# A change to a kernel

A Trainium2 kernel in raw Bass. Each change is traced through the code before it is run; then its result is given, and at the end why.

## The kernel

This version passes the check below. Parts that the changes do not touch are left out, as marked.

~~~python
from contextlib import ExitStack
import numpy as np
import concourse.bass as bass
from concourse import mybir
F32 = mybir.dt.float32
BF16 = mybir.dt.bfloat16
I32 = mybir.dt.int32
U32 = mybir.dt.uint32
ALU = mybir.AluOpType
ACT = mybir.ActivationFunctionType
AX_X = mybir.AxisListType.X
P = 128
S = 512
CH = S // P
H = 128
HEADS = 4
HD = H // HEADS
LAYERS = 3
FFN = 512
FB = FFN // P
VOCAB = 64
GRAMS = (3, 4, 5, 6, 7, 8)
NG = len(GRAMS)
HASHES = 25000
E = 8
EH = 256
EB = EH // P
DONE = 1 << 20
LATER_GATHERS = (7.05, 12.5, 21.34, 22.17, 59.24, 65.47, 86.1, 94.55, 101.98, 104.91, 113.22, 119.36)
SETUP_AT = {
    "pool sums": (31.5, 33, 34.5, 36),
    "pool rest": (39, 40),
    "dve front": (4, 7, 10, 13, 16, 19, 22, 25, 28, 31, 34),
    "dve middle": (38,),
    "dve back": (40, 41, 42),
    "dve layer1": (46, 50),
    "dve layer2": (60, 64),
}
FIRST_GATHERS = ((-15, -13.75, -12.5, -11.25, -10, -8.75, -7.5, -6.25, -5, -3.75, -2.5, -1.25), (-15, -13.75, -12.5, -11.25, -10, -8.75, -7.5, -6.25, -5, -3.75, -2.5, -1.25), (-15, -13.75, -12.5, -11.25, -10, -8.75, -7.5, -6.25, -5, -3.75, -2.5, -1.25), (-15, -13.75, -12.5, -11.25, -10, -8.75, -7.5, -6.25, -5, -3.75, -2.5, -1.25))
NEXT_GATHERS = ((30, 32.6, 35.2, 37.8, 40.4, 43, 45.6, 48.2, 50.8, 53.4, 56, 58.6), (30, 32.6, 35.2, 37.8, 40.4, 43, 45.6, 48.2, 50.8, 53.4, 56, 58.6), (30, 32.6, 35.2, 37.8, 40.4, 43, 45.6, 48.2, 50.8, 53.4, 56, 58.6), (30, 32.6, 35.2, 37.8, 40.4, 43, 45.6, 48.2, 50.8, 53.4, 56, 58.6))
LAGS = ((0.09, 11.97), (28.45, 40.29))
EARLY = ((-28.98, -2.51), (18.9, 32.82))
FIRST_UNIT = {
    "turn": (12.4, 18.4, 36.45, 56.1), "up": (15.8, 27, 44.4, 56.2), "down": (22.9, 32.4, 49.6),
    "up_weights": (9.9, 10, 31, 51.4), "copy_T": (11.4, 20.4, 37.4, 52.8), "relu": (16.4, 27.9, 48.4, 53),
    "normed": (7.4, 17.4, 31.4, 51), "biased": (16.4, 30, 45.9), "result": (24.4, 36.4, 50.9),
    "rows": (31.9, 43.8, 58.4)}
CLOSING = ((2.87, 3.04), (0.35, 0.57))
AT = {
    "pool rstd1": ((-145.21, 1.48, 0.25), (32.6, 0.79, 0.07), (-145.21, 1.48, 0.25), (32.6, 0.79, 0.07)),
    "pool rstd2": ((1.21, 3.35, 0.76), (2.66, 0.99, 0.49), (1.21, 3.35, 0.76), (2.66, 0.99, 0.49)),
    "act norm1_T": ((0.42, 1.94, -0.3), (1.29, 0, 3.24), (0.42, 1.94, -0.3), (1.29, 0, 3.24)),
    "act v": ((8.03, 5.59, 6.42), (5.29, 5.53, 6.08), (8.03, 5.59, 6.42), (5.29, 5.53, 6.08)),
    "act qkT": ((-12.08, 10.24, 7.54), (8.14, 11.51, 6.74), (-12.08, 10.24, 7.54), (8.14, 11.51, 6.74)),
    "act sq": ((19.47, 14.9, 15.77), (16.27, 16, 14.51), (19.47, 14.9, 15.77), (16.27, 16, 14.51)),
    "act ss1": ((27.41, 25.96, 26.16), (29.39, 27.01, 25.36), (27.41, 25.96, 26.16), (29.39, 27.01, 25.36)),
    "act xn2": ((0, 1.45, 0.68), (-131.63, -51.05, -27.12), (0, 1.45, 0.68), (-131.63, -51.05, -27.12)),
    "act norm2_T": ((-29.12, -39.86, -90.47), (2.18, 1.53, 1.85), (-29.12, -39.86, -90.47), (2.18, 1.53, 1.85)),
    "act gelu0": ((6.59, 7.37, 5.81), (6.54, 8.32, 4.78), (6.59, 7.37, 5.81), (6.54, 8.32, 4.78)),
    "act gelu1": ((-133.13, 4.16, -52.43), (-152.48, -86, 3.65), (-133.13, 4.16, -52.43), (-152.48, -86, 3.65)),
    "act ss2": ((11.78, 9.41, 96.5), (11.66, 10.23, 26.39), (11.78, 9.41, 96.5), (11.66, 10.23, 26.39)),
# ... lines 62 to 109 left out
FIRST_AT = {
# ... lines 111 to 158 left out
    "dve mom0": ((49.01,), (50.98,), (49.01,), (50.98,)),
    "dve x0": ((55.73,), (61.84,), (55.73,), (61.84,)),
    "dve row": ((3.29,), (3.34,), (3.29,), (3.34,)),
    "dve rn": ((18.99,), (12.1,), (18.99,), (12.1,)),
    "dve pick": ((45.26,), (46.24,), (45.26,), (46.24,)),
    "dve slot": ((62.46,), (66.06,), (62.46,), (66.06,)),
    "pe accT": ((23.67,), (25.55,), (23.67,), (25.55,)),
    "pe h0": ((40.43,), (42.85,), (40.43,), (42.85,)),
    "pe rT": ((23.68,), (32.7,), (23.68,), (32.7,)),
    "pe logits": ((43.09,), (43.68,), (43.09,), (43.68,)),
    "pe places": ((59.05,), (59.99,), (59.05,), (59.99,)),
}
TILE = 512
TC = TILE // P
SETS = 4
EARLY_ROUNDS = 2
SUB = 256
SC = SUB // P
EPS = 1e-5
ROW = H + 4
NORMS = 2 * LAYERS
OWN = NORMS - 1
APART = 0.35
WIDE = H + 1
LT_COLS = 4 * H + WIDE + FFN + FB * WIDE
EXPERT_COLS = EH + EB * H + EB + H
def columns(widths):
    at, out = 0, {}
    for name, width in widths:
        out[name] = slice(at, at + width)
        at += width
    return out, at
CONST, CONST_COLS = columns([
# ... lines 192 to 195 left out
PARAM, PARAM_COLS = columns([
# ... lines 197 to 199 left out
LW, _ = columns([("qk", 2 * H), ("v", H), ("g", H), ("o", WIDE), ("w1", FFN), ("w2", FB * WIDE)])
EW, _ = columns([("w1", EH), ("b1", EB), ("w2", EB * H), ("b2", H)])
UP_COLS = EH + EB
def constants(n_tokens):
# ... lines 204 to 213 left out
    sign = np.tile([-1.0, 1.0], half)
    cos, sin = np.repeat(np.cos(ang), 2, 1), np.repeat(np.sin(ang), 2, 1) * sign
    up = np.repeat(scale, 2, 1)[:, None, :] * decay[:, :, None]
    both = [(cos[:, None, :] * m, sin[:, None, :] * m) for m in (up, 1.0 / up)]
# ... lines 218 to 237 left out
def tower_program(nc, x, gram_table, layer_w, params, consts, expert_w, out):
    n_tokens = out.shape[0]
    batches = n_tokens // S
    pairs = batches // 2
    rows = n_tokens // P
    region = n_tokens + TILE
    tiles = n_tokens // SUB + E - 1
    units = -(-tiles // (2 * SETS)) * SETS
    early_tiles = 2 * SETS * EARLY_ROUNDS
    later = 2 * units + 2 * SETS - early_tiles
    assert later <= 80 and units >= 2 * SETS * EARLY_ROUNDS
    assert (n_tokens - 4 * S - E * (SUB - 1)) // SUB >= early_tiles
    slots = nc.dram_tensor("routed_rows", (E * region + TILE, ROW), F32, kind="Internal").ap()
    with ExitStack() as ctx:
        def sb(name, shape, dt=F32):
            return ctx.enter_context(nc.sbuf_tensor(name, shape, dt))
        def sem(name):
            return ctx.enter_context(nc.semaphore(name))
        def two(make, name, *a):
            return [make(f"{name}{s}", *a) for s in range(2)]
        def halves(name):
            return [[sem(f"{name}{st}_{h}") for h in range(2)] for st in range(2)]
# ... lines 260 to 274 left out
        def const(name):
            return con[:, CONST[name]]
        def param(name, k=None, width=1):
            a = par[:, PARAM[name]]
            return a if k is None else a[:, k * width:(k + 1) * width]
# ... lines 280 to 288 left out
        X = two(sb, "X", [P, CH, WIDE + 1])
# ... lines 290 to 302 left out
        V = two(sb, "V", [P, CH, H])
# ... lines 304 to 313 left out
        A = [hid[s][:, :, :, :].rearrange("p h (c x) (y q) -> p h c (x y) q", c=2, q=P) for s in range(2)]
# ... lines 315 to 323 left out
        top = two(sb, "top", [P, CH])
        picked = two(sb, "picked", [P, CH, E])
        pick_bf = two(sb, "pick_bf", [P, CH, E], BF16)
        place = two(sb, "place", [P, CH, E])
        slot_f = two(sb, "slot_f", [P, CH])
        slot = two(sb, "slot", [P, CH], U32)
        base = sb("base", [P, CH + 1, E])
        def lent(buf, at, shape, dt=F32):
            flat_buf = buf[:, :, :] if len(buf.shape) == 3 else buf[:, :, :, :].rearrange("p a c n -> p (a c) n")
            flat_buf = flat_buf.rearrange("p a n -> p (a n)")
            n = int(np.prod(shape))
            v = flat_buf[:, at:at + n]
            v = v if dt == buf.dtype else v.bitcast(dt)
            return v if len(shape) == 1 else v.rearrange("p (a n) -> p a n", a=shape[0])
        GP = NG * P
        PAIR = 2 * CH
        REST = rows - PAIR
        win = sb("win", [P, 8, rows])
        xf = lent(hid[0], 0, [P + 8])
        def hash_buffers(cols, make):
            n = cols.stop - cols.start
            f = [make(k, [NG, n]) for k in range(5)]
            return dict(cols=cols, n=n, hv=f[0], quot=f[1], limb=f[2:4], quot_i=f[4].bitcast(I32),
                        mod_i=[f[2].bitcast(I32), f[3].bitcast(I32), f[0].bitcast(I32)], lane=make(5, [4, n]))
        pair_hash = lent(hid[0], P + 8, [5 * NG + 4, PAIR])
        rest_hash = [lent(hid[1], 0, [NG, REST]), lent(hid[1], NG * REST, [NG, REST]), sb("rest_limb", [P, NG, REST])]
        spare_hash = lent(qm[1], 0, [2 * NG + 4, REST])
        hashes = [
            hash_buffers(slice(0, PAIR), lambda k, shape: pair_hash[:, k * NG:k * NG + shape[0], :]),
            hash_buffers(slice(PAIR, rows), lambda k, shape: (rest_hash[k][:, :, :] if k < 3
                         else spare_hash[:, (k - 3) * NG:(k - 3) * NG + shape[0], :]))]
        sched = sb("sched", [1, 2, early_tiles + later], I32)
# ... lines 356 to 380 left out
        psum = ctx.enter_context(nc.psum_tensor("psum", [P, 8, 512], F32))
        def bank(s, k):
            return psum[:, 4 * s + k, :]
        def unit_banks(it, j):
            if isinstance(it, int) and it == 0 and j < 2:
                return [bank(0, k) for k in ((0, 2, 0, 2), (0, 1, 0, 1))[j]]
            return [bank(j % 2, k) for k in range(4)]
        def chunks(ap):
            return ap.rearrange("p (c n) -> p c n", c=CH)
        s_con, s_par, s_lw, s_x = sem("con_loaded"), sem("par_loaded"), sem("lw_loaded"), sem("x_loaded")
        s_v = sem("vector_steps_done")
# ... lines 392 to 449 left out
        r_pos = two(sem, "places_in_psum")
        r_slot = two(sem, "slots_ready")
        r_done = two(sem, "rows_scattered")
        e_pad = sem("tile_ends_padded")
        def each_set(name):
            return [sem(f"{name}{j}") for j in range(SETS)]
# ... lines 456 to 468 left out
        def nth(it, per, k):
            return it * per + (k + 1)
        def tile_of(it, j, t):
            tile = it * 2 * SETS + (2 * j + t)
            return slice(tile, tile + 1) if isinstance(it, int) else bass.ds(tile, 1)
        def expert_of(eng, it, j, t):
            return eng.value_load(sched[0:1, 1, tile_of(it, j, t)], min_val=0, max_val=E - 1)
        def weights(ex, name, first=0, width=None):
            at = EW[name].start + first
            stop = EW[name].stop if width is None else at + width
            return ew[:, bass.ds(ex, 1), at:stop]
        def flat(ap):
            return ap.rearrange("p a n -> p (a n)")
        def expert_up(ex):
            return ew[:, bass.ds(ex, 1), 0:UP_COLS].rearrange("p a n -> p (a n)")
        def wait_apart(eng, signal, value, carrier):
            eng.wait_ge(signal, value)
            eng.sem_inc(carrier, 1)
        ATTEND, FEED = 29.8, 14.4
        FIRST, EMBED, ROUTE = 20, 70.6, 62
        def one_by_one(lag, *parts):
            start = lag
            for part, length in parts:
                for point in part:
                    yield start + point
                start += length
        def by_progress(*streams):
            at = [next(stream, DONE) for stream in streams]
            while min(at) < DONE:
                n = at.index(min(at))
                at[n] = next(streams[n], DONE)
        def sequences(s, h, attend, feed):
            for it in range(pairs):
                for l in range(LAYERS):
                    yield attend(it, s, l, h), ATTEND
                    yield feed(it, s, l, h), FEED
        def early(part, after=0):
            for point in part:
                yield after + APART * point
        def beside(s, h, embed, route):
            yield early(embed(0, s, h)), FIRST + ROUTE + LAGS[s][h] - EARLY[s][h]
            for it in range(pairs):
                if it + 1 < pairs:
                    yield embed(it + 1, s, h), EMBED
                    yield route(it, s, h), ROUTE if it + 2 < pairs else ROUTE + EMBED
                else:
                    yield early(route(it, s, h), CLOSING[s][h]), 0
        def spaced(part, name):
            for n, _ in enumerate(part):
                yield SETUP_AT[name][n]
        def main_program(embed, attend, feed, route, *others, setup=None, first_unit=None):
            streams = [(s, h, LAGS[s][h]) for s in range(2) for h in range(2)]
            by_progress(*[one_by_one(lag + FIRST, *sequences(s, h, attend, feed)) for s, h, lag in streams],
                        *[one_by_one(EARLY[s][h], *beside(s, h, embed, route)) for s, h, _ in streams],
                        *[one_by_one(EARLY[s][h], *other(s, h)) for s, h, _ in streams for other in others],
                        *([one_by_one(LAGS[0][0], (setup(), 0))] if setup else []),
                        *([one_by_one(FIRST + pairs * LAYERS * (ATTEND + FEED), (first_unit(), 0))] if first_unit else []))
        def at(name, it, s, h, l=0):
            if it == 0:
                return FIRST_AT[name][2 * s + h][l]
            return AT[name][2 * s + h][l]
        def half_chunks(h):
            return range(2 * h, 2 * h + 2)
        CS = [slice(2 * h, 2 * h + 2) for h in range(2)]
        TS = [slice(2 * h * P, (2 * h + 2) * P) for h in range(2)]
        def wide(ap):
            return ap[:, 0:2 * WIDE].rearrange("p (c n) -> p c n", n=WIDE)
        def bank_a(s, h):
            return bank(s, 2 * h)
        def bank_b(s, h):
            return bank(s, 2 * h + 1)
        @block.sync
        def _(sp):
            def pad_rows(at):
                sp.dma_start(slots[at, :].rearrange("(p c) w -> p c w", p=P), pad[:, :, :]).then_inc(e_pad, 16)
# ... lines 544 to 556 left out
            pad_rows(slice(E * region, E * region + SUB))
            for it in range(1, pairs):
                for s in range(2):
                    sp.wait_ge(hot[s], nth(it - 1, 2, 1))
                    sp.dma_start(xb[s][:, :], x[it * 2 + s:it * 2 + s + 1, :].partition_broadcast(P))\
                      .then_inc(x_in[s], 16)
            for s in range(2):
                sp.wait_ge(x_in[s], 16 * pairs)
            def load_rows(off, j, t):
                sp.dma_start(er[j][:, SC * t:SC * (t + 1), :],
                             slots[off, :].rearrange("(c p) w -> p c w", p=P)).then_inc(e_in[j], 16)
            def rows_of(it, j):
                for t in range(2):
                    off = sp.value_load(sched[0:1, 0, tile_of(it, j, t)], min_val=0, max_val=E * region)
                    load_rows(bass.ds(off, SUB), j, t)
            def next_rows(it, j):
                sp.wait_ge(e_hb, nth(it, SETS, j))
                rows_of(it + 1, j)
            for h in range(2):
                for s in range(2):
                    sp.wait_ge(acc_step[s][h], pairs * NG)
            for e in range(E):
                sp.dma_start(ew[:, e, :], expert_w[e]).then_inc(e_w, 16)
            sp.wait_ge(s_hash_f, FIRST_TILES)
            for s in range(2):
                sp.wait_ge(r_done[s], 16 * CH * (pairs - 2))
            for j in range(3):
                rows_of(0, j)
            sp.wait_ge(y_p[0], nth(pairs * LAYERS - 1, 2, 1))
            rows_of(0, 3)
            for j in range(3):
                next_rows(0, j)
            sp.wait_ge(s_hash_f, ENDS)
            for e in range(E):
                end = sp.value_load(pad_from[0:1, e:e + 1], min_val=0, max_val=E * region)
                pad_rows(bass.ds(end, SUB))
            next_rows(0, 3)
            for s in range(2):
                sp.wait_ge(r_done[s], 16 * CH * pairs)
            sp.wait_ge(e_pad, 16 * (E + 1))
            sp.wait_ge(s_hash_f, SCHEDULED)
            with sp.Fori(EARLY_ROUNDS - 1, units // SETS) as it:
                for j in range(SETS):
                    next_rows(it, j)
            for j in range(SETS):
                sp.wait_ge(e_in[j], (units // SETS + 1) * 32)
            sp.wait_ge(e_w, 16 * E)
        @block.gpsimd
        def _(pool):
            pool.memset(xi[:, :], 0).then_inc(s_p, 1)
            r24, r12 = pow(1 << 40, 1, HASHES), pow(1 << 20, 1, HASHES)
            for k, v in enumerate((r24, r12, -HASHES)):
# ... lines 609 to 613 left out
                def times(k):
                    return mult_i[:, k:k + 1].unsqueeze(2).to_broadcast([P, NG, b["n"]])
                def after(ins):
                    done[0] += 1
                    ins.then_inc(s_p, 1)
                    pool.wait_ge(s_p, done[0])
# ... lines 620 to 629 left out
            def mod_rest(b, ready):
                def times(k):
                    return mult_i[:, k:k + 1].unsqueeze(2).to_broadcast([P, NG, b["n"]])
                yield
                pool.wait_ge(s_hash_f, ready)
                done[0] += 1
                pool.tensor_tensor(b["quot_i"], b["quot_i"], times(2), ALU.mult).then_inc(s_p, 1)
                yield
                pool.wait_ge(s_p, done[0])
                pool.tensor_tensor(b["mod_i"][0], b["mod_i"][0], b["quot_i"], ALU.add).then_inc(s_hash_i, 1)
            for part in (mod_sum(hashes[0], PAIR_MOD), mod_rest(hashes[0], PAIR_QUOT)):
                for _ in part:
                    pass
            pool.wait_ge(s_hash_f, PAIR_IDX)
            def setup():
                yield from spaced(mod_sum(hashes[1], REST_MOD), "pool sums")
                yield from spaced(mod_rest(hashes[1], REST_QUOT), "pool rest")
            step = [0]
            def link(ins):
                step[0] += 1
                ins.then_inc(s_pool, 1)
                pool.wait_ge(s_pool, step[0])
            def gathered(it, s, h):
                for n in range(2 * NG):
                    yield (FIRST_GATHERS[2 * s + h], NEXT_GATHERS[2 * s + h], LATER_GATHERS)[min(it, 2)][n]
                    if n == 0 and it == 1:
                        pool.wait_ge(s_hash_f, REST_IDX)
                    if n == 0 and it:
                        pool.wait_ge(acc_step[s][h], it * NG)
                    g, c = n // 2, 2 * h + n % 2
                    at = (it * 2 + s) * CH + c
                    pool.indirect_dma_start(grams[s][:, g, c, :], None, gram_table,
                                            bass.IndirectOffsetOnAxis(ap=idx_all[:, g, at:at + 1], axis=0))\
                        .then_inc(g_done[s][h], 16)
            def gathers(s, h):
                for it in range(pairs):
                    yield gathered(it, s, h), (FIRST + LAGS[s][h] - EARLY[s][h], 72, 3 * (ATTEND + FEED))[min(it, 2)]
            def norm_rstd(it, s, k, h):
                pool.wait_ge(n_ss[s][h], nth(it, OWN, k))
                pool.tensor_tensor(rstd[s][:, CS[h]], ss[s][:, CS[h]], const("half")[:, 0:2], ALU.pow)\
                    .then_inc(n_rstd[s][h], 1)
            def rstd_in_place(ap):
                return pool.tensor_tensor(ap, ap, const("half")[:, 0:2].unsqueeze(2), ALU.pow)
            def embed(it, s, h):
                yield at("pool rstd0", it, s, h)
                pool.wait_ge(x0_mom[s], nth(it, 2, h))
                rstd_in_place(side_mom[s][:, CS[h], 1:2]).then_inc(x0_scale[s], 1)
                yield at("pool rstd", it, s, h)
                pool.wait_ge(x0_ss[s], nth(it, 2, h))
                pool.tensor_tensor(rstd0[s][:, CS[h]], ss0[s][:, CS[h]], const("half")[:, 0:2], ALU.pow)\
                    .then_inc(x0_r[s], 1)
            def attend(it, s, l, h):
                if l:
                    yield at("pool rstd1", it, s, h, l)
                    norm_rstd(it, s, 2 * l - 1, h)
                yield at("pool gr", it, s, h, l)
                n = CH * HEADS // 2
                c = slice(h * n, (h + 1) * n)
                pool.wait_ge(y_ms[s], nth(it * LAYERS + l, 2, h))
                pool.tensor_tensor(gr[s][:, c], ms[s][:, c], const("half")[:, 0:n], ALU.pow).then_inc(y_r[s], 1)
            def feed(it, s, l, h):
                yield at("pool rstd2", it, s, h, l)
                norm_rstd(it, s, 2 * l, h)
            def route(it, s, h):
                yield at("pool rstd_r", it, s, h)
                pool.wait_ge(r_mom[s], nth(it, 2, h))
                rstd_in_place(row[s][:, CS[h], H + 2:H + 3]).then_inc(r_scale[s], 1)
                yield at("pool scatter", it, s, h)
                pool.wait_ge(r_slot[s], nth(it, 2, h))
                for c in half_chunks(h):
                    pool.indirect_dma_start(slots, bass.IndirectOffsetOnAxis(ap=slot[s][:, c:c + 1], axis=0),
                                            row[s][:, c, :], None).then_inc(r_done[s], 16)
            def store_rows(j, count=TC):
                for c in range(count):
                    pool.indirect_dma_start(out, bass.IndirectOffsetOnAxis(ap=e_id[:, j, c:c + 1], axis=0),
                                            ey[j][:, c, :], None, bounds_check=n_tokens - 1, oob_is_err=False)\
                        .then_inc(e_out[j], 16)
            def first_unit():
                for j in range(3):
                    yield FIRST_UNIT["rows"][j]
                    pool.wait_ge(e_ys, nth(0, SETS, j + 2))
                    store_rows(j)
            main_program(embed, attend, feed, route, gathers, setup=setup, first_unit=first_unit)
            for s in range(2):
                for h in range(2):
                    pool.wait_ge(g_done[s][h], pairs * (16 * NG * 2))
            def rows_out(it, last=False):
                for j in range(SETS):
                    wait_apart(pool, e_ys, nth(it, SETS, j + 2), waits_passed)
                    store_rows(j, SC if last and j == SETS - 1 and tiles < 2 * units else TC)
            pool.wait_ge(e_ys, nth(0, SETS, SETS + 1))
            store_rows(SETS - 1)
# ... lines 722 to 724 left out
            for j in range(SETS):
                unused = TC - SC if j == SETS - 1 and tiles < 2 * units else 0
                pool.wait_ge(e_out[j], 16 * ((units // SETS) * TC - unused))
        @block.scalar
        def _(act):
            act.wait_ge(s_hash_T, 1)
            for part in (slice(0, PAIR), slice(PAIR, rows)):
                for n in range(2):
                    last = act.activation(win[:, 4 * n:4 * n + 4, part],
# ... lines 734 to 737 left out
            def embed(it, s, h):
                yield at("act accT", it, s, h)
                act.wait_ge(accT_p[s], nth(it, 2, h))
                act.activation(side_T[s][:, TS[h]], bank_b(s, h)[:, 0:2 * P], ACT.Copy).then_inc(accT_s[s], 1)
                yield at("act h0", it, s, h)
                act.wait_ge(h0_p[s], nth(it, 2, h))
                act.activation(h0[s][it % 2][:, CS[h], :], chunks(bank_b(s, h))[:, 0:2, :], ACT.Copy).then_inc(h0_s[s], 1)
                yield at("act ss0", it, s, h)
                act.wait_ge(x0_s[s], nth(it, 2, h))
                square_sums(ss0, squares0, X0, s, h, x0_ss[s])
            def square_sums(dst, scratch, src, s, h, ready):
                for c in half_chunks(h):
                    last = act.activation(scratch[s][:, c, :], src[s][:, c, 1:], ACT.Square, scale=float(H) ** -0.5,
                                          accum_out=dst[s][:, c:c + 1])
                last.then_inc(ready, 1)
            def norm_apply(s, h, src, scale):
                for c in half_chunks(h):
                    last = act.activation(xn[s][:, c, :], src[s][:, c, 1:WIDE], ACT.Copy, scale=scale[s][:, c:c + 1])
                last.then_inc(n_out[s][h], 1)
            def norm_T(it, s, k, h, src, w, b):
                act.wait_ge(xT_p[s][h], nth(it, NORMS, k))
                act.activation(xT[s][:, TS[h]], src[:, 0:2 * P], ACT.Identity, bias=b, scale=w).then_inc(xT_s[s][h], 1)
# ... lines 760 to 807 left out
            def route(it, s, h):
                yield at("act rT", it, s, h)
                act.wait_ge(rT_p[s], nth(it, 2, h))
                act.activation(side_T[s][:, TS[h]], bank_b(s, h)[:, 0:2 * P], ACT.Copy).then_inc(rT_s[s], 1)
            def copy_T(it, j):
                act.wait_ge(e_T, nth(it, SETS, j))
                act.activation(exT[j][:, :], unit_banks(it, j)[0], ACT.Copy).then_inc(e_xT, 1)
            def relu(it, j, blocks=range(EB)):
                for b in blocks:
                    act.wait_ge(e_hp, nth(it, SETS * EB, EB * j + b))
                    for t in range(2):
                        c = slice(SUB * t, SUB * (t + 1))
                        last = act.activation(eh[j][:, b, c], unit_banks(it, j)[1 + b][:, c], ACT.Relu,
                                              bias=up_w[j % 2][t][:, EH + b:EH + b + 1])
                    last.then_inc(e_hs, 1)
            def up_weights(it, j):
                if not (isinstance(it, int) and it == 0 and j < 2):
                    act.wait_ge(e_hs, nth(it, SETS * EB, EB * (j - 2) + EB - 1))
                for t in range(2):
                    ex = expert_of(act, it, j, t)
                    last = act.activation(up_w[j % 2][t], expert_up(ex), ACT.Copy)
                last.then_inc(e_up, 1)
            def first_unit():
                yield FIRST_UNIT["up_weights"][0]
                act.wait_ge(s_hash_f, FIRST_TILES)
                act.wait_ge(e_w, 16 * E)
                act.wait_ge(y_p[0], nth(pairs * LAYERS - 1, 2, 1))
                up_weights(0, 0)
                yield FIRST_UNIT["up_weights"][1]
# ... lines 837 to 859 left out
            def units_of(it, last_early=False):
                relu(it, 0)
                copy_T(it, 2)
                up_weights(it, 2)
                relu(it, 1)
                copy_T(it, 3)
                up_weights(it, 3)
                relu(it, 2)
                copy_T(it + 1, 0)
                if last_early:
                    act.wait_ge(s_hash_f, SCHEDULED)
                up_weights(it + 1, 0)
                relu(it, 3)
                copy_T(it + 1, 1)
                up_weights(it + 1, 1)
            for it in range(1, EARLY_ROUNDS):
                units_of(it, last_early=it == EARLY_ROUNDS - 1)
            with act.Fori(EARLY_ROUNDS, units // SETS) as it:
                units_of(it)
        @block.vector
        def _(dve):
            step = [0]
            def link(ins):
                step[0] += 1
                ins.then_inc(s_v, 1)
                dve.wait_ge(s_v, step[0])
# ... lines 886 to 888 left out
            def hash_front(b):
                hv, quot, quot_i, lane, limb, mod_i = (b[k] for k in ("hv", "quot", "quot_i", "lane", "limb", "mod_i"))
                def byte(j):
                    return win[:, j, b["cols"]]
# ... lines 893 to 924 left out
                dve.tensor_copy(mod_i[2], hv).then_inc(s_hash_f, 1)
            def hash_middle(b, sums):
                yield
                dve.wait_ge(s_hash_i, sums)
                link(dve.tensor_copy(b["quot"], b["mod_i"][0]))
                dve.tensor_scalar(b["quot_i"], b["quot"], 1.0 / HASHES, None, ALU.mult).then_inc(s_hash_f, 1)
            def hash_back(b, sums):
                hv, quot, n = b["hv"], b["quot"], b["n"]
                yield
                dve.wait_ge(s_hash_i, sums)
                link(dve.tensor_copy(hv, b["mod_i"][0]))
                link(dve.tensor_scalar(quot, hv, 0.0, float(HASHES), ALU.is_lt, ALU.mult))
# ... lines 937 to 946 left out
            def at_once(*parts):
                for part in parts:
                    for _ in part:
                        pass
# ... lines 951 to 956 left out
            def split_pemb():
                rest = pemb[:, :]
                for n in range(3):
                    link(dve.tensor_copy(pemb_part[:, n, :], rest))
                    if n < 2:
                        link(dve.tensor_tensor(pemb_rest[:, :], rest, pemb_part[:, n, :], ALU.subtract))
                        rest = pemb_rest[:, :]
                for n, rows in enumerate((slice(0, VOCAB), slice(VOCAB, P))):
                    dve.tensor_copy(pemb_bf[rows, 0, :], pemb_part[rows, n, :])
                dve.tensor_copy(pemb_bf[0:VOCAB, 1, :], pemb_part[0:VOCAB, 2, :])
                link(dve.memset(pemb_bf[VOCAB:P, 1, :], 0.0))
            split_pemb()
            dve.tensor_copy(before_bf[:, :], const("before"))
# ... lines 970 to 977 left out
            def centred(w):
                link(dve.tensor_reduce(w[:, :, 0:1], w[:, :, 1:], axis=AX_X, op=ALU.add))
                link(dve.tensor_scalar(w[:, :, 0:1], w[:, :, 0:1], 1.0 / H, None, ALU.mult))
                link(dve.tensor_tensor(w[:, :, 1:], w[:, :, 1:], w[:, :, 0:1].to_broadcast([P, w.shape[1], H]), ALU.subtract))
# ... lines 982 to 1000 left out
            def centre(l):
                yield
                wv = lw[:, l, LW["v"]].rearrange("p (n d) -> p n d", d=HD)
                link(dve.tensor_reduce(vmean[:, :], wv, axis=AX_X, op=ALU.add))
                link(dve.tensor_scalar(lw[:, l, LW["o"]], lw[:, l, LW["o"]], 0.5, None, ALU.mult))
                centred(lw[:, l, LW["o"]].unsqueeze(1))
                yield
                centred(lw[:, l, LW["w2"]].rearrange("p (f n) -> p f n", f=FB))
                link(dve.scalar_tensor_tensor(wv, vmean[:, :].unsqueeze(2).to_broadcast([P, HEADS, HD]),
                                              -1.0 / HD, wv, ALU.mult, ALU.add))
# ... lines 1011 to 1014 left out
            def centred_layer(l):
                yield from centre(l)
                dve.sem_inc(s_hash_f, 1)
            def setup():
                yield from spaced(hash_front(hashes[1]), "dve front")
                yield from spaced(hash_middle(hashes[1], 3), "dve middle")
                yield from spaced(hash_back(hashes[1], 4), "dve back")
                yield from spaced(centred_layer(1), "dve layer1")
                yield from spaced(centred_layer(2), "dve layer2")
            def norm_apply(s, h, src, scale):
                dve.tensor_tensor(xn[s][:, CS[h], :], src[s][:, CS[h], 1:WIDE],
                                  scale[s][:, CS[h]].unsqueeze(2).to_broadcast([P, 2, H]), ALU.mult).then_inc(n_out[s][h], 1)
            def side_norm(s, h, src, moments, ready):
                for c in half_chunks(h):
                    last = dve.bn_stats(side_stats[s][:, c, :], src[:, c, :])
                link(last)
                for c in half_chunks(h):
                    last = dve.bn_aggr(moments[:, c, :], side_stats[s][:, c, :])
                link(last)
                dve.tensor_scalar(moments[:, CS[h], 1:2], moments[:, CS[h], 1:2], EPS, None, ALU.add).then_inc(ready, 1)
            def side_norm_apply(s, h, src, moments, dst):
                for c in half_chunks(h):
                    last = dve.tensor_scalar(dst[:, c, :], src[:, c, :], moments[:, c, 0:1], moments[:, c, 1:2],
                                             ALU.subtract, ALU.mult)
                return last
# ... lines 1040 to 1115 left out
            def feed(it, s, l, h):
                k = it * LAYERS + l
                cs = CS[h]
                yield at("dve x", it, s, h, l)
                dve.wait_ge(ff_p[s], nth(k, 2, h))
                dve.wait_ge(y1_s[s], nth(k, 2, h))
                dve.tensor_tensor(X[s][:, cs, 0:WIDE], wide(bank_a(s, h)), Y1[s][:, cs, 0:WIDE], ALU.add).then_inc(x_s[s], 1)
            tile_no = con[0:1, CONST["tile"]][:, 0:later]
            def running_sum(counts):
                link(dve.tensor_copy(cum[0:1, 0:1], counts[:, 0:1]))
                for e in range(1, E):
                    link(dve.tensor_tensor(cum[0:1, e:e + 1], cum[0:1, e - 1:e], counts[:, e:e + 1], ALU.add))
            def full_tiles(dst, extra):
                link(dve.tensor_tensor(cnt[0:1, 0, :], base[0:1, 0, :], con[0:1, CONST["region"]], ALU.subtract))
                link(dve.tensor_scalar(cnt_i[0:1, 0, :], cnt[0:1, 0, :], float(extra), None, ALU.add))
                link(dve.tensor_scalar(cnt_i[0:1, 0, :], cnt_i[0:1, 0, :], SUB.bit_length() - 1, None,
                                       ALU.logical_shift_right))
                link(dve.tensor_copy(cnt[0:1, dst, :], cnt_i[0:1, 0, :]))
# ... lines 1134 to 1154 left out
            def route(it, s, h):
# ... lines 1156 to 1171 left out
                def each(a):
                    return a.unsqueeze(2).to_broadcast([P, 2, E])
# ... lines 1174 to 1198 left out
                link(dve.tensor_scalar(slot[s][:, cs], slot_f[s][:, cs], 0.0, None, ALU.add))
                dve.tensor_copy(slot_f[s][:, cs], slot[s][:, cs]).then_inc(r_slot[s], 1)
                if it == pairs - 3 and s == 1 and h == 1:
                    first_tiles()
            def tiles_left():
                full_tiles(1, SUB - 1)
                link(dve.tensor_tensor(cnt[0:1, 2, :], cnt[0:1, 1, :], taken[0:1, 0:E], ALU.subtract))
                running_sum(cnt[0:1, 2, :])
                link(dve.tensor_tensor(cnt[0:1, 3, :], cnt[0:1, 1, :], taken[0:1, 1:E + 1], ALU.subtract))
            def tiles_before():
                link(dve.tensor_tensor(past, cum[0:1, :].unsqueeze(1).to_broadcast([1, later, E]),
                                       tile_no.unsqueeze(2).to_broadcast([1, later, E]), ALU.is_le))
                link(dve.tensor_reduce(tiled[0:1, 0, :], past, axis=AX_X, op=ALU.add))
                link(dve.tensor_tensor(pastn, past,
                                       cnt[0:1, 3, :].unsqueeze(1).to_broadcast([1, later, E]), ALU.mult))
                link(dve.tensor_reduce(tiled[0:1, 1, :], pastn, axis=AX_X, op=ALU.add))
            def schedule():
                link(dve.tensor_tensor(tiled[0:1, 2, :], tile_no, tiled[0:1, 1, :], ALU.subtract))
                link(dve.tensor_scalar(tiled[0:1, 2, :], tiled[0:1, 2, :], taken[0:1, 0:1], None, ALU.add))
                link(dve.tensor_scalar(tiled[0:1, 2, :], tiled[0:1, 2, :], float(SUB), None, ALU.mult))
                link(dve.scalar_tensor_tensor(tiled[0:1, 2, :], tiled[0:1, 0, :], float(region), tiled[0:1, 2, :],
                                              ALU.mult, ALU.add))
                link(dve.tensor_scalar(sched[0:1, 0, early_tiles:], tiled[0:1, 2, :], float(E * region), None, ALU.min))
                dve.tensor_scalar(sched[0:1, 1, early_tiles:], tiled[0:1, 0, :], float(E - 1), None, ALU.min).then_inc(s_hash_f, 1)
            def normed(it, j):
                dve.wait_ge(e_in[j], (it + 1) * 32)
                for c in range(TC):
                    last = dve.tensor_scalar(exn[j][:, c, :], er[j][:, c, 0:H], er[j][:, c, H + 1:H + 2],
                                             er[j][:, c, H + 2:H + 3], ALU.subtract, ALU.mult)
                last.then_inc(e_xn, 1)
            def biased(it, j, first=False):
                ex = [expert_of(dve, it, j, t) for t in range(2)]
                if first:
                    dve.wait_ge(e_w, 16 * E)
                else:
                    dve.wait_ge(e_ys, nth(it - 1, SETS, j + 2))
                for t in range(2):
                    c = slice(SC * t, SC * (t + 1))
                    dve.tensor_tensor(ehb[j][:, c, :], er[j][:, c, 0:H],
                                      weights(ex[t], "b2").to_broadcast([P, SC, H]), ALU.add)
                dve.tensor_copy(e_id_in[:, j, :].unsqueeze(2), er[j][:, :, H:H + 1].bitcast(U32)).then_inc(e_hb, 1)
            def result(it, j, first=False):
                dve.wait_ge(e_yp, nth(it, SETS, j))
                dve.wait_ge(e_hb, nth(it, SETS, j))
                if not first:
                    wait_apart(dve, e_out[j], it * (16 * TC), waits_passed)
                dve.tensor_copy(e_id[:, j, :], e_id_in[:, j, :])
                dve.tensor_tensor(ey[j][:, :, :], chunks(unit_banks(it, j)[3]), ehb[j][:, :, :], ALU.add).then_inc(e_ys, 1)
            def tiles_of(it):
                for j in range(SETS):
                    if j == 0:
                        normed(it, SETS - 1)
                    else:
                        normed(it + 1, j - 1)
                    result(it, j)
                    if j < 2:
                        biased(it, j + 2)
                    else:
                        biased(it + 1, j - 2)
            def first_unit():
                dve.sem_inc(e_ys, 2)
                yield FIRST_UNIT["normed"][0]
                dve.wait_ge(xT_p[0][1], pairs * NORMS)
                normed(0, 0)
                yield FIRST_UNIT["biased"][0]
                dve.wait_ge(s_hash_f, FIRST_TILES)
                biased(0, 0, first=True)
                yield FIRST_UNIT["normed"][1]
                normed(0, 1)
                yield FIRST_UNIT["result"][0]
                result(0, 0, first=True)
                yield FIRST_UNIT["biased"][1]
                biased(0, 1, first=True)
                yield FIRST_UNIT["normed"][2]
                normed(0, 2)
                yield FIRST_UNIT["result"][1]
                result(0, 1, first=True)
                yield FIRST_UNIT["biased"][2]
                biased(0, 2, first=True)
                yield FIRST_UNIT["result"][2]
                result(0, 2, first=True)
                yield FIRST_UNIT["normed"][3]
                normed(0, 3)
            main_program(embed, attend, feed, route, setup=setup, first_unit=first_unit)
            dve.tensor_scalar(pad_from[0:1, :], base[0:1, 0, :], 0.0, None, ALU.add).then_inc(s_hash_f, 1)
            biased(0, 3, first=True)
            normed(1, 0)
            result(0, 3, first=True)
            tiles_left()
            biased(1, 0)
            normed(1, 1)
            tiles_before()
            biased(1, 1)
            schedule()
            normed(1, 2)
            dve.wait_ge(s_hash_f, SCHEDULED)
            for it in range(1, EARLY_ROUNDS):
                tiles_of(it)
            with dve.Fori(EARLY_ROUNDS, units // SETS) as it:
                tiles_of(it)
        @block.tensor
        def _(pe):
            def mm(dst, lhsT, rhs, start=True, stop=True):
                return pe.matmul(dst, lhsT, rhs, start=start, stop=stop)
            pe.wait_ge(s_hash_f, BYTES_CAST)
            for w in range(8):
                last = pe.transpose(bank(1, 2 + w // 4)[:, (w % 4) * P:(w % 4) * P + P], xf[:, w:w + P], eye)
            last.then_inc(s_hash_T, 1)
            pe.wait_ge(s_par, 16)
            mm(psum[0:VOCAB, 2, 0:H], param("byte_emb"), param("enc_byte"))
            mm(psum[VOCAB:P, 2, 0:H], param("byte_emb"), param("enc_byte")).then_inc(s_hash_T, 1)
            pe.wait_ge(s_gate_t, 2)
            pe.wait_ge(s_con, 32)
            pe.wait_ge(s_hash_f, FIRST_SETUP)
            def transposes(dst, src, cs):
                for c in cs:
                    last = pe.transpose(dst[:, c * P:(c + 1) * P], src[:, c, :], eye)
                return last
            def half_transposes(dst, src, h):
                for c in half_chunks(h):
                    last = pe.transpose(dst[:, (c % 2) * P:(c % 2 + 1) * P], src[:, c, :], eye)
                return last
            def norm_T(it, s, k, h, dst):
                pe.wait_ge(n_out[s][h], nth(it, NORMS, k))
                half_transposes(dst, xn[s], h).then_inc(xT_p[s][h], 1)
            def chunk(c):
                return slice(c * P, (c + 1) * P)
# ... lines 1326 to 1342 left out
            def attend(it, s, l, h):
# ... lines 1344 to 1347 left out
                yield at("pe proj", it, s, h, l)
                if it == 0 and l:
                    pe.wait_ge(s_hash_f, (FIRST_SETUP, SETUP_1, SETUP_2)[l])
                pe.wait_ge(xT_s[s][h], nth(it, NORMS, 2 * l))
                if l == 1 and it:
                    pe.wait_ge(r_pk[s], nth(it - 1, 2, h))
                if l == 2 and it + 1 < pairs:
                    pe.wait_ge(accT_s[s], nth(it + 1, 2, h))
                for c in half_chunks(h):
# ... lines 1357 to 1408 left out
            def feed(it, s, l, h):
# ... lines 1410 to 1416 left out
                for f in range(FB):
                    if f == 2:
                        if l == 0 and it:
                            pe.wait_ge(rT_s[s], nth(it - 1, 2, h))
                        if l == 1 and it:
                            pe.wait_ge(r_slot[s], nth(it - 1, 2, h))
                        if l == 2 and it + 1 < pairs:
                            pe.wait_ge(h0_s[s], nth(it + 1, 2, h))
                    last = mm((a, b)[f // 2][:, (f % 2) * 2 * P:(f % 2 + 1) * 2 * P], w1[:, chunk(f)], xT[s][:, TS[h]])
                    if f % 2:
                        last.then_inc(f_p[s], 1)
                for f in range(FB):
# ... lines 1429 to 1431 left out
                    for i in range(2):
                        mm(wide(a)[:, i, :], hid[s][:, h, f, chunk(i)], w2[:, f, :], f == 0 and i == 0, False)
                for i in range(2):
                    last = mm(wide(a)[:, i, :], three_bf[:, :], bias2[:, l * WIDE:(l + 1) * WIDE], False, i == 1)
                last.then_inc(ff_p[s], 1)
            def route(it, s, h):
                k, b = (it + 1) * LAYERS, bank_b(s, h)
                yield at("pe rT", it, s, h)
                pe.wait_ge(r_n[s], nth(it, 2, h))
                if it + 1 < pairs:
                    pe.wait_ge(sc_s[s], nth(k, 4, 2 * h + 1))
                half_transposes(b, side_n[s], h).then_inc(rT_p[s], 1)
                yield at("pe logits", it, s, h)
                pe.wait_ge(rT_s[s], nth(it, 2, h))
                if it + 1 < pairs:
                    pe.wait_ge(f_s[s], nth(k, 4, 2 * h + 1))
                for c in half_chunks(h):
# ... lines 1449 to 1451 left out
                pe.wait_ge(r_pk[s], nth(it, 2, h))
                if it + 1 < pairs:
                    pe.wait_ge(sc_s[s], nth(k + 1, 4, 2 * h + 1))
                p = pick_bf[s][:, CS[h], :].rearrange("p c e -> p (c e)")
                mm(b[:, 0:2 * E], before_bf[:, :], p)
                mm(b[:, 2 * E:4 * E], ones_bf[:, :], p).then_inc(r_pos[s], 1)
            def turn(it, j):
                pe.wait_ge(e_xn, nth(it, SETS, j))
                if isinstance(it, int) and it == 0 and 1 <= j <= 2:
                    pe.wait_ge(e_hs, nth(0, EB, EB * (j - 1)) + EB - 1)
                transposes(unit_banks(it, j)[0], exn[j], range(TC)).then_inc(e_T, 1)
            def up(it, j, blocks=range(EB)):
                pe.wait_ge(e_xT, nth(it, SETS, j))
                pe.wait_ge(e_up, nth(it, SETS, j))
                for b in blocks:
                    for t in range(2):
                        c = slice(SUB * t, SUB * (t + 1))
                        last = mm(unit_banks(it, j)[1 + b][:, c], up_w[j % 2][t][:, chunk(b)], exT[j][:, c])
                    last.then_inc(e_hp, 1)
            def experts(it, j):
                return [expert_of(pe, it, j, t) for t in range(2)]
            def down(it, j, ex=None):
                ex = ex or experts(it, j)
                pe.wait_ge(e_hs, nth(it, SETS * EB, EB * j + EB - 1))
                pe.wait_ge(e_ys, nth(it, SETS, j))
                for c in range(TC):
                    for b in range(EB):
                        last = mm(unit_banks(it, j)[3][:, chunk(c)], eh[j][:, b, chunk(c)],
                                  flat(weights(ex[c // SC], "w2", b * H, H)), b == 0, b == EB - 1)
                last.then_inc(e_yp, 1)
            def first_unit():
# ... lines 1483 to 1487 left out
                first = experts(0, 0)
                pe.wait_ge(x_s[0], nth(pairs * LAYERS - 1, 2, 1))
                up(0, 0)
                second = experts(0, 1)
                yield FIRST_UNIT["turn"][1]
                turn(0, 1)
                yield FIRST_UNIT["down"][0]
                down(0, 0, first)
                yield FIRST_UNIT["up"][1]
                pe.wait_ge(r_slot[0], nth(pairs - 1, 2, 0))
                up(0, 1)
                yield FIRST_UNIT["down"][1]
                down(0, 1, second)
                yield FIRST_UNIT["turn"][2]
                turn(0, 2)
                yield FIRST_UNIT["up"][2]
                third = experts(0, 2)
                pe.wait_ge(e_ys, nth(0, SETS, 3))
                up(0, 2)
                yield FIRST_UNIT["down"][2]
                pe.wait_ge(r_slot[0], nth(pairs - 1, 2, 1))
                down(0, 2, third)
                yield FIRST_UNIT["turn"][3]
                turn(0, 3)
                yield FIRST_UNIT["up"][3]
                up(0, 3)
            main_program(embed, attend, feed, route, first_unit=first_unit)
            turn(1, 0)
            down(0, 3)
            turn(1, 1)
            def units_of(it):
                up(it, 0)
                turn(it, 2)
                up(it, 1)
                down(it, 0)
                turn(it, 3)
                up(it, 2)
                down(it, 1)
                turn(it + 1, 0)
                up(it, 3)
                down(it, 2)
                turn(it + 1, 1)
                down(it, 3)
            for it in range(1, EARLY_ROUNDS):
                units_of(it)
            pe.wait_ge(s_hash_f, SCHEDULED)
            with pe.Fori(EARLY_ROUNDS, units // SETS) as it:
                units_of(it)
def packed(inputs):
    a = {k: np.asarray(v) for k, v in inputs.items()}
    def t(name):
        return a["L0_attn_" + name]
    def heads(w):
        return w.transpose(0, 2, 1, 3).reshape(LAYERS, H, H)
    def col(v):
        return v.reshape(-1, P).T
    def widened(w):
        return np.concatenate([np.zeros_like(w[..., :1]), w], -1)
    def rep(v):
        return np.broadcast_to(v.reshape(1, -1), (P, v.size))
# ... lines 1548 to 1564 left out
def kernel(**inputs):
    import concourse.bacc as bacc
    from concourse.bass_utils import run_bass_kernel_spmd
    nc = bacc.Bacc("TRN2", target_bir_lowering=False, num_devices=1)
    batches = np.shape(inputs["x"])[0]
    arrays = {k: np.ascontiguousarray(v) for k, v in packed(inputs).items()}
    args = [nc.dram_tensor(k, v.shape, mybir.dt.from_np(v.dtype), kind="ExternalInput").ap()
            for k, v in arrays.items()]
    out = nc.dram_tensor("out", (batches * S, H), F32, kind="ExternalOutput").ap()
    tower_program(nc, *args, out)
    r = run_bass_kernel_spmd(nc, [arrays], core_ids=[0])
    return r.results[0]["out"].reshape(batches, S, H)
~~~

## The check

Each version is built for the chip and then run in the instruction-level simulator with its race detector on. The run must end, and the outputs must be finite and agree with the reference within bounds. A version can fail by a data race, a semaphore race, a deadlock, NaN or inf, wrong values, a read of memory that it has not written, or a refusal by the build. The simulator fills memory that was never written with NaN and refuses most reads of bytes that still belong to an earlier tile. The race detector takes semaphore waits and drains, with what follows from them, as order. Queue order serves between TensorE's matmuls and transposes, except in the row-tile case below; on another engine it does not order a compute instruction's write after an earlier compute instruction's read, whatever the distance. It also counts as data races, when nothing orders them, two engines on one PSUM bank and 32-partition quadrant, reads included; two matmuls from different row tiles of one tiling mode into one bank and quadrant; and two Pool instructions in which different Q7 cores both read or both write the same 16 partitions, the cores being counted from each operand's start partition. A wait on an engine's compute instruction covers its earlier compute instructions. Most reads of SBUF or PSUM bytes last written under another tensor's name are refused, padding included.

## Change 1, to the kernel above

~~~diff
--- before.py
+++ after.py
@@ -28,22 +28,22 @@
 DONE = 1 << 20
 LATER_GATHERS = (7.05, 12.5, 21.34, 22.17, 59.24, 65.47, 86.1, 94.55, 101.98, 104.91, 113.22, 119.36)
 SETUP_AT = {
-    "pool sums": (31.5, 33, 34.5, 36),
-    "pool rest": (39, 40),
-    "dve front": (4, 7, 10, 13, 16, 19, 22, 25, 28, 31, 34),
-    "dve middle": (38,),
-    "dve back": (40, 41, 42),
+    "pool sums": (38.1, 38.2, 38.3, 38.4),
+    "pool rest": (45.2, 45.3),
+    "dve front": (-30, -29.5, -29, -25, -24, -9, -8, -7, -6, -5, -4),
+    "dve middle": (42.2,),
+    "dve back": (50, 51, 52),
     "dve layer1": (46, 50),
     "dve layer2": (60, 64),
 }
 FIRST_GATHERS = ((-15, -13.75, -12.5, -11.25, -10, -8.75, -7.5, -6.25, -5, -3.75, -2.5, -1.25), (-15, -13.75, -12.5, -11.25, -10, -8.75, -7.5, -6.25, -5, -3.75, -2.5, -1.25), (-15, -13.75, -12.5, -11.25, -10, -8.75, -7.5, -6.25, -5, -3.75, -2.5, -1.25), (-15, -13.75, -12.5, -11.25, -10, -8.75, -7.5, -6.25, -5, -3.75, -2.5, -1.25))
-NEXT_GATHERS = ((30, 32.6, 35.2, 37.8, 40.4, 43, 45.6, 48.2, 50.8, 53.4, 56, 58.6), (30, 32.6, 35.2, 37.8, 40.4, 43, 45.6, 48.2, 50.8, 53.4, 56, 58.6), (30, 32.6, 35.2, 37.8, 40.4, 43, 45.6, 48.2, 50.8, 53.4, 56, 58.6), (30, 32.6, 35.2, 37.8, 40.4, 43, 45.6, 48.2, 50.8, 53.4, 56, 58.6))
+NEXT_GATHERS = ((11.6, 13.1, 14.6, 16.1, 17.6, 19.1, 20.6, 22.1, 23.6, 25.1, 26.6, 28.1), (15, 16.6, 18.2, 19.8, 21.4, 23, 24.6, 26.2, 27.8, 29.4, 31, 32.6), (13.55, 15.25, 16.95, 18.65, 20.35, 22.05, 23.75, 25.45, 27.15, 28.85, 30.55, 32.25), (17.7, 19.7, 21.7, 23.7, 25.7, 27.7, 29.7, 31.7, 33.7, 35.7, 37.7, 39.7))
 LAGS = ((0.09, 11.97), (28.45, 40.29))
 EARLY = ((-28.98, -2.51), (18.9, 32.82))
 FIRST_UNIT = {
     "turn": (12.4, 18.4, 36.45, 56.1), "up": (15.8, 27, 44.4, 56.2), "down": (22.9, 32.4, 49.6),
     "up_weights": (9.9, 10, 31, 51.4), "copy_T": (11.4, 20.4, 37.4, 52.8), "relu": (16.4, 27.9, 48.4, 53),
-    "normed": (7.4, 17.4, 31.4, 51), "biased": (16.4, 30, 45.9), "result": (24.4, 36.4, 50.9),
+    "normed": (7.4, 17.4, 31.4, 51, 57.4), "biased": (16.4, 30, 45.9), "result": (24.4, 36.4, 50.9),
     "rows": (31.9, 43.8, 58.4)}
 CLOSING = ((2.87, 3.04), (0.35, 0.57))
 AT = {
@@ -171,7 +171,7 @@
 TILE = 512
 TC = TILE // P
 SETS = 4
-EARLY_ROUNDS = 2
+EARLY_ROUNDS = 3
 SUB = 256
 SC = SUB // P
 EPS = 1e-5
@@ -336,7 +336,7 @@
             v = v if dt == buf.dtype else v.bitcast(dt)
             return v if len(shape) == 1 else v.rearrange("p (a n) -> p a n", a=shape[0])
         GP = NG * P
-        PAIR = 2 * CH
+        PAIR = 4 * CH
         REST = rows - PAIR
         win = sb("win", [P, 8, rows])
         xf = lent(hid[0], 0, [P + 8])
@@ -584,13 +584,15 @@
                 rows_of(0, j)
             sp.wait_ge(y_p[0], nth(pairs * LAYERS - 1, 2, 1))
             rows_of(0, 3)
-            for j in range(3):
+            for j in range(SETS):
                 next_rows(0, j)
             sp.wait_ge(s_hash_f, ENDS)
             for e in range(E):
                 end = sp.value_load(pad_from[0:1, e:e + 1], min_val=0, max_val=E * region)
                 pad_rows(bass.ds(end, SUB))
-            next_rows(0, 3)
+            for it in range(1, EARLY_ROUNDS - 1):
+                for j in range(SETS):
+                    next_rows(it, j)
             for s in range(2):
                 sp.wait_ge(r_done[s], 16 * CH * pairs)
             sp.wait_ge(e_pad, 16 * (E + 1))
@@ -652,7 +654,7 @@
             def gathered(it, s, h):
                 for n in range(2 * NG):
                     yield (FIRST_GATHERS[2 * s + h], NEXT_GATHERS[2 * s + h], LATER_GATHERS)[min(it, 2)][n]
-                    if n == 0 and it == 1:
+                    if n == 0 and it == 2:
                         pool.wait_ge(s_hash_f, REST_IDX)
                     if n == 0 and it:
                         pool.wait_ge(acc_step[s][h], it * NG)
@@ -1244,8 +1246,10 @@
                     wait_apart(dve, e_out[j], it * (16 * TC), waits_passed)
                 dve.tensor_copy(e_id[:, j, :], e_id_in[:, j, :])
                 dve.tensor_tensor(ey[j][:, :, :], chunks(unit_banks(it, j)[3]), ehb[j][:, :, :], ALU.add).then_inc(e_ys, 1)
-            def tiles_of(it):
+            def tiles_of(it, between=(None,) * SETS):
                 for j in range(SETS):
+                    if between[j]:
+                        between[j]()
                     if j == 0:
                         normed(it, SETS - 1)
                     else:
@@ -1279,20 +1283,19 @@
                 result(0, 2, first=True)
                 yield FIRST_UNIT["normed"][3]
                 normed(0, 3)
+                yield FIRST_UNIT["normed"][4]
+                normed(1, 0)
             main_program(embed, attend, feed, route, setup=setup, first_unit=first_unit)
             dve.tensor_scalar(pad_from[0:1, :], base[0:1, 0, :], 0.0, None, ALU.add).then_inc(s_hash_f, 1)
             biased(0, 3, first=True)
-            normed(1, 0)
             result(0, 3, first=True)
-            tiles_left()
+            normed(1, 1)
             biased(1, 0)
-            normed(1, 1)
-            tiles_before()
+            normed(1, 2)
             biased(1, 1)
-            schedule()
-            normed(1, 2)
+            tiles_of(1, between=(None, tiles_left, tiles_before, schedule))
             dve.wait_ge(s_hash_f, SCHEDULED)
-            for it in range(1, EARLY_ROUNDS):
+            for it in range(2, EARLY_ROUNDS):
                 tiles_of(it)
             with dve.Fori(EARLY_ROUNDS, units // SETS) as it:
                 tiles_of(it)
@@ -1512,8 +1515,9 @@
                 yield FIRST_UNIT["up"][3]
                 up(0, 3)
             main_program(embed, attend, feed, route, first_unit=first_unit)
+            pe.wait_ge(r_slot[1], nth(pairs - 1, 2, 1))
+            down(0, 3)
             turn(1, 0)
-            down(0, 3)
             turn(1, 1)
             def units_of(it):
                 up(it, 0)
~~~

### Trace

1. Hunks in order.
 - `SETUP_AT`: the second hash's positions. `NEXT_GATHERS`: pair-1 gather positions. `FIRST_UNIT["normed"]`: a fifth entry.
 - `EARLY_ROUNDS` 2→3: `early_tiles`, `later`, `sched`, loop bounds.
 - `PAIR` 2·CH→4·CH: 16 columns of `win`, `idx_all`; `pair_hash` in `hid[0]`; `REST`.
 - sync: `next_rows(0, 3)` before ENDS, a `next_rows(1, j)` loop after the pads.
 - gpsimd: REST_IDX wait moves from `it == 1` to `it == 2`.
 - vector: `between` in `tiles_of`; `normed(1, 0)` into `first_unit`; tail reordered.
 - tensor: new wait on `r_slot[1]`, `down(0, 3)` (bank(1,3)) before `turn(1, 0)` (bank(0,0)).

2. Does the first hash cover every gather that no longer waits? `at = (it * 2 + s) * CH + c`: it=0 gives columns 0..7, it=1 gives 8..15, it=2 starts at 16. `hashes[0]` covers `slice(0, 16)`, and Pool waits for PAIR_IDX before `setup`. Columns from 16 on are gathered only after the moved REST_IDX wait. Pool is one queue, so the first it=2 gather of each stream holds. Covered.

3. Space: `pair_hash` takes (5·6+4)·16 = 544 elements from 136, ending at 680. `hid[0]` is indexed as two halves of FB·256, 2048 elements, so it fits. The rest buffers shrink.

4. Can the setup positions deadlock? They are absolute plus 0.09. DVE front ends at -4; Pool sums run 38.1..38.4; DVE middle at 42.2 waits for sums 3; Pool rest 45.2, 45.3 wait for REST_QUOT; DVE back from 50 waits for sums 4. Each consumer lies after its producer. List lengths are unchanged. Back ends at 52 while layer1 says 46, 50: the generator is sequential, so layer1 simply follows at once, and the `s_hash_f` count order stays REST_IDX, SETUP_1, SETUP_2. PE asks for SETUP_1 near 20.09 + 44.2 = 64, later than 52.

5. The pair-1 gathers start at 20.09 + 11.6 = 31.7 for (0,0), 46.97 for (0,1), about 62 and 78 for s=1. Each waits `acc_step[s][h]` ≥ NG before overwriting `grams`. The embeds for it=0 sit at EARLY + 0.35·point, roughly -6 to 57 at the latest, so the producers come earlier. REST gathers come near 99, after Pool rest at 45. No cycle.

6. Does the later hash back collide with stream 1? `rest_hash` lies in `hid[1]` and `qm[1]`; attend(0, 1, 0, 0) starts at 48.45, and back ends at 52. The uses of `A[1]` and `qm[1]` follow norm1_T, projection and qkT inside that attend. The last back instruction is followed at once by layer1's `link(...)`, whose wait covers the earlier DVE work, so later DVE instructions are ordered. Whether the first overwriter depends on a DVE instruction issued after 52 is in left-out attend lines; nothing printed shows a conflict.

7. Tile counts. `early_tiles` = 24, `later` = 2·units + 8 − 24; their sum is unchanged, so `sched` keeps its width. Both asserts use the new value. For 32 batches: tiles 71, units 36, later 56, and (16384−2048−2040)//256 = 48 ≥ 24. The 24 tiles are counted at `pairs - 3`, and sync waits for the scatters of pairs−2 iterations. first_tiles is left out, but its size follows `early_tiles`.

8. Sync trace. `next_rows(0, 3)` needs `e_hb` ≥ 4, that is `biased(0, 3)`. On DVE the ENDS increment precedes it, and `biased(0, 3)` waits only for `e_w`. Then pads, then `next_rows(1, j)` needs `e_hb` ≥ 5..8: `biased(1, 0)` and `(1, 1)` in the tail, `(1, 2)` and `(1, 3)` at j=0, 1 of `tiles_of(1)`. Round 2 reads `sched` 16..23, early entries. Its full tiles lie below each expert's end, so the pad rows written beyond the end do not overlap. The Fori starts at 2 and loads round 3, entries 24 on, after SCHEDULED.

9. DVE trace. `normed(1, 0)` waits `e_in[0]` ≥ 64: sync issues that load once `e_hb` ≥ 1, already met. It overwrites `exn[0]`, read by `turn(0, 0)`; `result(0, 0)` before it waits `e_yp` ≥ 1, on a PE matmul after that turn. `normed(1, 1)` and `(1, 2)` follow `result(0, 3)`, which waits `e_yp` ≥ 4. Increment order of `e_xn` is unchanged.
 `tiles_of(1)`: `normed(1, 3)` needs `next_rows(0, 3)`; `normed(2, 0)` needs `e_hb` ≥ 5; `normed(2, 2)` needs 7, given at j=0. None needs SCHEDULED. `schedule` runs at j=3; sync reaches its SCHEDULED wait only after these loads.
 `tiles_of(2)` calls `biased(3, 0)`, entry 24, after `dve.wait_ge(s_hash_f, SCHEDULED)`. ACT waits in `units_of(2, last_early=True)` before `up_weights(3, 0)`. PE's Fori has its own wait.

10. Reordered bookkeeping: `tiles_left`, `tiles_before`, `schedule` keep their order and their links; `schedule` writes `sched` from 24, disjoint from entries being read. Where `past` lives is left out.

11. PE: is bank(1,3) free at `down(0, 3)`? It is `bank_b(1, 1)`, used by the last route. Formerly `turn(1, 0)`'s wait on `e_xn` ≥ 5 came from a `normed` after the whole main program; that has moved. The new `pe.wait_ge(r_slot[1], nth(pairs - 1, 2, 1))` = 2·pairs replaces it, after DVE's reads of places. The PSUM page of the Trainium skill makes engines sharing a bank × quadrant an error, and this wait closes that.
 DVE's route does not need `down(0, 3)`. `turn(1, 0)` writes bank 0, whose earlier transpose was read by `copy_T(0, 2)`; `up(0, 2)` waited `e_xT` ≥ 3.

12. Does ACT still match? `down(0, 3)` needs `e_hs` ≥ 8, `relu(0, 3)`; `copy_T(1, 0)` needs `turn(1, 0)`, now later. If ACT ran `copy_T(1, 0)` first, this would lock. Those lines are left out, but `FIRST_UNIT` gives four `copy_T` and four `relu` entries, fitting units 0..3, with `relu(0, 3)` inside the main program and `copy_T(1, 0)` after it. No cycle is shown.

13. Result buffers: `result(1, j)` waits `e_out[j]` ≥ 64, from `store_rows` of round 0; Pool stores sets 0..2 in first_unit and set 3 after. `biased(1, 0)` waits `e_ys` ≥ 3.

14. Weighing: nothing printed fails. The riskiest new access is `down(0, 3)` writing bank(1,3), closed by the added `r_slot[1]` wait; the remaining doubt is the hash buffers in `hid[1]` and `qm[1]`. The forecast is that the version passes.

Verdict before the run: it passes the check (chance of passing: 73 in 100).

### Result

The version passed the check.

## Why change 1 passed

A near version failed with a data race:

~~~text
PsumBankConflict: PSUM bank conflict (core 0): PE WRITE(psum) and the earlier DVE READ(psum) both use PSUM bank 7, partitions 0-31, and nothing orders them: the earlier instruction is DVE instruction #5331 and engine PE is only synchronized with DVE instructions through #5324.
Prior Instruction I-22685 : DVE TensorTensor wait:S[vector_steps_done]>=1466 out=[dt.float32@place1_set+16:[[32, 128], [1, 16]]] in=[dt.float32@psum_set+3584:[[4096, 128], [1, 16]], dt.float32@base_set+16:[[40, 128], [1, 16]]] op=AluOpType.add  update:S[vector_steps_done]++1
[cut]
~~~

From that version to this one:

~~~diff
--- before.py
+++ after.py
@@ -1516,4 +1516,5 @@
                 up(0, 3)
             main_program(embed, attend, feed, route, first_unit=first_unit)
+            pe.wait_ge(r_slot[1], nth(pairs - 1, 2, 1))
             down(0, 3)
             turn(1, 0)
~~~

The tightest place is `down(0, 3)`, now ahead of `turn(1, 0)`. Its output is `unit_banks(0, 3)[3]`, which is `bank(1, 3)`, PSUM bank 7. That is also `bank_b(1, 1)`, where the last route of set 1, half 1 leaves its places for DVE to read.

Before the change `turn(1, 0)` came first and waited for `e_xn` at 5. That fifth increment came from `normed(1, 0)`, issued on DVE after `main_program` and so after every route. The change moves it into `first_unit` and swaps the two PE calls, so this cover is gone. The other waits in `down(0, 3)` do not replace it: `e_ys` at 4 is met by `result(0, 1)`, and `e_hs` comes from ACT.

The added `pe.wait_ge(r_slot[1], nth(pairs - 1, 2, 1))` asks for 2·pairs, the increment that ends the last set-1 route. By the check's rule that a wait on an engine's compute instruction covers its earlier compute instructions, it also covers the read of the places.

The near version lacks only this line. Its message shows a PE write to bank 7 unordered with DVE #5331, which reads `psum_set+3584` (3584/512 = 7) into `place1_set+16`; PE is synchronized only through #5324. The printed part of the message does not name the PE instruction; the one line that differs stands just before `down(0, 3)`, the next PE call to write bank 7. The rule, one bank and quadrant for two engines, is in the check and the PSUM page.

On a chip. No chip run of this version is shown, and a pass in the simulator leaves that open.

The trace in hindsight. The forecast was right. Step 11 decided it: it found `bank(1, 3)` equal to `bank_b(1, 1)`, the lost cover from `e_xn` ≥ 5, and the `r_slot[1]` wait that replaces it. No step's conclusion is proved false; step 6 only misnames a buffer, since the part in `qm[1]` is `spare_hash`, not `rest_hash`. Step 6 left open who first overwrites the hash buffers in `hid[1]` and `qm[1]`; those attend lines are left out, and the pass settles it for the simulator. Step 12 inferred the ACT order from the lengths of the `FIRST_UNIT` tuples, a guess over left-out lines; the run ended, so no such lock occurred. Step 7's 32 batches are an assumed size, and step 10 could not place `past`.

To carry over. When a producer is moved earlier or two PE calls are swapped, list what its semaphore wait also covered by engine order, above all reads of a reused PSUM bank, and find the wait that now covers each.
